# A change to a kernel

A Trainium2 kernel in raw Bass. Each change is traced through the code before it is run; then its result is given, and at the end why.

## The inputs

From the reference program:

~~~python
kernel_name = 'mk_hybrid_d2_jaxref_r4_5d9b63'
~~~

The reference program's inputs, by name, type and shape:

~~~text
L0_attn_a_x: float32 [8, 512, 256]
L0_attn_a_W_q: float32 [256, 256]
L0_attn_a_W_k: float32 [256, 256]
L0_attn_a_W_v: float32 [256, 256]
L0_attn_a_W_o: float32 [256, 256]
L0_attn_a_W_down_kv: float32 [256, 64]
L0_attn_a_W_up_k: float32 [64, 256]
L0_attn_a_W_up_v: float32 [64, 256]
L0_attn_b_Wqkv: float32 [256, 768]
L0_attn_b_Wo: float32 [256, 256]
L0_ffn_Wg: float32 [256, 256]
L0_ffn_bg: float32 [256]
L0_ffn_We: float32 [8, 256, 256]
L0_ffn_be: float32 [8, 256]
L1_attn_a_qkv_w: float32 [768, 256]
L1_attn_a_out_w: float32 [256, 256]
L1_attn_a_out_b: float32 [256]
L1_attn_b_w_dk: float32 [256, 128]
L1_attn_b_b_dk: float32 [128]
L1_attn_b_w_dv: float32 [256, 128]
L1_attn_b_b_dv: float32 [128]
L1_attn_b_w_uk: float32 [128, 256]
L1_attn_b_b_uk: float32 [256]
L1_attn_b_w_uv: float32 [128, 256]
L1_attn_b_b_uv: float32 [256]
L1_attn_b_w_o: float32 [256, 256]
L1_attn_b_b_o: float32 [256]
L1_ffn_Wr: float32 [256, 8]
L1_ffn_W1: float32 [8, 256, 1024]
L1_ffn_W2: float32 [8, 1024, 256]
~~~

## The kernel

This version passes the check below. Parts that the changes do not touch are left out, as marked.

~~~python
from contextlib import ExitStack
import numpy as np
import concourse.bass as bass
from concourse import mybir
F32, BF16, F16 = mybir.dt.float32, mybir.dt.bfloat16, mybir.dt.float16
I32, U32 = mybir.dt.int32, mybir.dt.uint32
ALU, ACT, AX = mybir.AluOpType, mybir.ActivationFunctionType, mybir.AxisListType
P = 128
NB, S, D = 8, 512, 256
H, HD = 16, 16
E = 8
F = 1024
# ... lines 13 to 30 left out
RANK_TILES = 8
HALF_W = 2 * F
X_SCALE, W1_TOP, W2_TOP = 16.0, 4.0, 16384.0
XPLACES = 3
RANKED = [range(0, 1), range(1, 2), range(2, 4), range(4, 6), range(6, 8)]
def dispatch(pool, g, rows, xe, tiles, scattered, paced_by=None):
    for n, i in enumerate(tiles):
        if paced_by:
            pool.wait_ge(paced_by, n + 1)
        pool.indirect_dma_start(out=xe, out_offset=bass.IndirectOffsetOnAxis(ap=g["slot"][:, i:i + 1], axis=0),
                                in_=rows[:, i, :], in_offset=None, bounds_check=xe.shape[0] - 1,
                                oob_is_err=False).then_inc(scattered, 16)
def routed_small(nc, g, ins, results):
# ... lines 44 to 46 left out
    with ExitStack() as ctx:
# ... lines 48 to 56 left out
        we, be = sb("we", [P, 2, E * D], F32), sb("be", [P, E * D], F32)
# ... lines 58 to 78 left out
        slots_ready, te_ready = sem("slots_ready"), sem("tile_experts_ready")
        scattered = [sem(f"dispatched{h}") for h in range(2)]
# ... lines 81 to 93 left out
        def _(pool):
# ... lines 95 to 97 left out
            for h in range(2):
                pool.wait_ge(slots_ready, h + 1)
                dispatch(pool, g, XN, xe[h], range(HALF_TILES * h, HALF_TILES * h + HALF_TILES), scattered[h],
# ... lines 101 to 106 left out
        def _(sp):
            sp.dma_start(wg[:, :, :], ins["wg"]).then_inc(gate_loaded, 16)
            sp.dma_start(bg[:, :], ins["bg"]).then_inc(gate_loaded, 16)
            def load(n):
                half, rows = place(n)
                if n % EXPERT_TILES == 0:
                    sp.wait_ge(scattered[half], 16 * HALF_TILES)
# ... lines 114 to 129 left out
        def _(pe):
# ... lines 131 to 150 left out
            def count(h):
                pe.wait_ge(oh_ready, h + 1)
                flat = ohb[:, :, :].rearrange("p t e -> p (t e)")
                pe.matmul(psR[:, :, :].rearrange("p t e -> p (t e)"), g["before"][:, :], flat, start=True,
                          stop=True).then_inc(counted, 1)
                pe.matmul(psC[:, :, :].rearrange("p t e -> p (t e)"), g["ones"][:, :], flat, start=True,
                          stop=True).then_inc(counted, 1)
# ... lines 158 to 174 left out
            for q in range(1, NQ):
                turn_normal(q)
                score(q - 1)
                if q == NQ // 2 + 1:
                    count(0)
            score(NQ - 1)
            pe.wait_ge(l_taken, 2 * NQ)
            count(1)
# ... lines 183 to 193 left out
        def _(act):
# ... lines 195 to 205 left out
            def exps(q):
                for t in range(4):
                    i = 4 * q + t
                    act.wait_ge(top_done, i * 3 + 4 - t % 2)
                    if i >= 2:
                        act.wait_ge(exp_done, i - 1)
                    act.activation(ex[:, t % 2, :], lg[:, i // 2 % 4, t % 2, :], ACT.Exp, bias=ntop[:, i:i + 1],
                                   accum_out=sums[:, i:i + 1]).then_inc(exp_done, 1)
# ... lines 214 to 222 left out
            for q in range(NQ):
# ... lines 224 to 227 left out
                exps(q)
# ... lines 229 to 233 left out
        def _(dve):
# ... lines 235 to 262 left out
            def slots(h):
# ... lines 264 to 284 left out
                dve.tensor_copy(slot[:, ts], rank[:, :]).then_inc(slots_ready, 1)
# ... lines 286 to 315 left out
class Results:
# ... lines 317 to 323 left out
    def gather(self, pool, q, paced_by=None, start=0):
        g = self.g
        for n, i in enumerate(range(4 * q, 4 * q + 4)):
# ... lines 327 to 358 left out
def routed_large(nc, g, ins, last_layer):
    X, XN, slot, rows = g["X"], g["XN"], g["slot"], g["rows"]
    token = TOKEN_LAST if last_layer else TOKEN
    to = ins["out"] if last_layer else g["next_rows"]
    WIDTH = D if last_layer else D + 2
    MV, RSTD, con = g["MV"], g["RSTD"], g["con"]
    GT = RANK_TILES
    FC = F // P
    QT = CAP // P
    with ExitStack() as ctx:
# ... lines 369 to 376 left out
        TOPS, SPREAD = slice(2 * GT * E, 2 * GT * E + P), slice(2 * GT * E + P, 2 * GT * E + P + 2)
        wg, xnT = sb("wg", [P, 2, 32], F32), sb("xnT", [P, 2, 2, S], F32)
        lgT = sb("lgT", [P, 2, P], F32)
        lg, rk = sb("lg", [P, NT, E], F32), sb("rk", [P, GT, E], F32)
        over = sb("over", [P, GT, E], F32)
        ohb = sb("ohb", [P, GT, E], BF16)
        tots, incs = ({n: sb(f"{of}{n}", [P, E, n + 1], F32) for n in (4, GT)} for of in ("tot", "inc"))
        resets = {4: con["resets_carry4"], GT: con["resets_carry"]}
# ... lines 385 to 391 left out
            power, inverse, wscale = sb("power", [P, 2], F32), sb("inverse", [P, 2], F32), sb("wscale", [P, 2, 2], F32)
            ones2 = sb("ones2", [2, P], F32)
        xin, xT = sb("xin", [P, XPLACES, QT, ROW_W], F32), sb("xT", [P, 2, 2, 2, S], F16)
        xnn, gate = sb("xnn", [P, 2, QT, D], F32), sb("gate", [P, 2, QT], F32)
        hT = sb("hT", [P, 2, FC, S], F16)
        y, st = sb("y", [P, 2, QT, D + 2], F32), sb("st", [P, QT, 6], F32)
        scattered, slots_ready = sem("scattered"), sem("slots_ready")
        gate_loaded, root, rstd_done, xn_ready = sem("gate_loaded"), sem("root"), sem("rstd_done"), sem("xn_ready")
        n_ready, n_taken = sem("normal_turned"), sem("normal_taken")
        wg_cleared, s_ready, s_taken = sem("gate_cleared"), sem("scores_ready"), sem("scores_taken")
        l_ready, l_taken = sem("logits_ready"), sem("logits_taken")
        oh_ready, counted, steps = sem("one_hot_ready"), sem("counted"), sem("steps")
        shifted, exp_done, gated = sem("shifted"), sem("exp_done"), sem("gated")
        w_loaded = [sem(f"w_loaded{i}") for i in range(2)]
        x_loaded = [sem(f"x_loaded{i}") for i in range(XPLACES)]
        sent = [sem(f"sent{i}") for i in range(2)]
        kept, xnn_ready = sem("kept"), sem("tokens_normal")
        y_added, y_stats, y_done = sem("y_added"), sem("y_stats"), sem("y_done")
        t_ready, t_taken = sem("t_ready"), sem("t_taken")
        h_ready, y_ready = sem("h_ready"), sem("y_ready")
        x_high, h_high, h_taken = sem("x_high"), sem("h_high"), sem("h_taken")
        gates_scaled = sem("gates_scaled")
        w_tops, tops_turned, tops_masked, tops_spread = (sem(n) for n in ("w_tops", "tops_turned", "tops_masked",
                                                                          "tops_spread"))
        scales_ready, w_high, w_scaled = sem("scales_ready"), sem("w_high"), sem("w_scaled")
        w_first, w_split, ones2_set = sem("w_first"), sem("w_split"), sem("ones2_set")
        w_kept = [sem(f"w_kept{i}") for i in range(2)]
        block = ctx.enter_context(nc.Block())
        def tiles_of(n):
            return slice(4 * RANKED[n][0], 4 * RANKED[n][-1] + 4)
        def piece(of, k):
            return of[:, k // 2, k % 2 * HALF_W // 2:(k % 2 + 1) * HALF_W // 2]
        def low_part(eng, e, k, done):
            p = e % 2
            eng.wait_ge(w_high, 4 * e + k + 1)
            eng.wait_ge(w_scaled, 4 * e + k + 1)
            eng.tensor_tensor(piece(w16[:, p, 1], k), piece(w32[:, p], k), piece(w16[:, p, 0], k), ALU.subtract).then_inc(
                done, 1)
        @block.gpsimd
        def _(pool):
            if not last_layer:
                pool.memset(ones2[:, :], 1.0).then_inc(ones2_set, 1)
            pool.memset(wg[:, :, :], 0.0).then_inc(wg_cleared, 1)
            pool.wait_ge(g["cleared"], 16 * g["clears"])
            for n in range(len(RANKED)):
                pool.wait_ge(slots_ready, n + 1)
                dispatch(pool, g, rows, g["cap_xe"], range(NT)[tiles_of(n)], scattered)
            pool.wait_ge(kept, 16 * NB)
            for e in range(E):
                if not last_layer and e + 1 < E:
                    for k in range(4):
                        low_part(pool, e + 1, k, w_split)
                for t in range(QT):
                    pool.wait_ge(y_added if last_layer else y_done, e * QT + (t + 1))
                    pool.indirect_dma_start(
                        out=to, out_offset=bass.IndirectOffsetOnAxis(ap=xin[:, e % XPLACES, t, token:token + 1].bitcast(I32), axis=0),
                        in_=y[:, e % 2, t, 0:WIDTH], in_offset=None, bounds_check=T - 1, oob_is_err=False).then_inc(
                            sent[e % 2], 16)
        @block.sync
        def _(sp):
            def weights(e, p):
                if last_layer:
                    sp.dma_start(w16[:, p], g["w_parts"][e]).then_inc(w_loaded[p], 16)
                    return
                sp.dma_start(w32[:, p, 0, :].rearrange("p (c f) -> p c f", c=2), ins["w1"][e]).then_inc(w_loaded[p], 16)
                sp.dma_start(w32[:, p, 1, :].rearrange("p (f d) -> p f d", d=D), ins["w2"][e]).then_inc(w_loaded[p], 16)
            def keep_parts(e, p):
                if e == 0:
                    sp.wait_ge(w_first, 4)
                else:
                    sp.wait_ge(w_split, 4 * e)
                sp.dma_start(g["w_parts"][e], w16[:, p]).then_inc(w_kept[p], 16)
            def tokens(e):
                place, before = e % XPLACES, e - XPLACES
                if before >= 0:
                    sp.wait_ge(sent[before % 2], 16 * QT * (before // 2 + 1))
                sp.dma_start(xin[:, place, :, :], g["cap_xe"][e * CAP:(e + 1) * CAP, :].rearrange(
                    "(q p) d -> p q d", p=P)).then_inc(x_loaded[place], 16)
            sp.wait_ge(wg_cleared, 1)
            sp.dma_start(wg[:, :, 0:E], ins["wg"]).then_inc(gate_loaded, 16)
# ... lines 472 to 477 stand in the diff
            for e in range(XPLACES):
                tokens(e)
            if last_layer:
# ... lines 481 to 488 stand in the diff
                    if e + 2 < E:
                        weights(e + 2, e % 2)
                    if XPLACES <= e + 2 < E:
                        tokens(e + 2)
                for p in range(2):
                    sp.wait_ge(w_kept[p], 16 * (E // 2))
            sp.wait_ge(kept, 16 * NB)
            for p in range(2):
                sp.wait_ge(sent[p], 16 * QT * (E // 2))
        @block.tensor
        def _(pe):
            def turn_normal(q):
                pe.wait_ge(xn_ready, 4 * q + 4)
                for c in range(2):
                    if q:
                        pe.wait_ge(n_taken, 2 * q + (c - 1))
                    for t in range(4):
                        last = pe.transpose(psT[:, c, t * P:(t + 1) * P], XN[:, 4 * q + t, c * P:(c + 1) * P], g["ident"][:, :])
                    last.then_inc(n_ready, 1)
            def score(q):
                pe.wait_ge(n_taken, 2 * q + 2)
                if q >= 2:
                    pe.wait_ge(s_taken, q - 1)
                for c in range(2):
                    for t in range(4):
                        last = pe.matmul(psY[32 * t:32 * t + 32, q % 2, 0:P], wg[:, c, :], xnT[:, q % 2, c, t * P:(t + 1) * P],
                                         start=(c == 0), stop=(c == 1))
                last.then_inc(s_ready, 1)
            def turn_scores(q):
                pe.wait_ge(s_taken, q + 1)
                if q >= 2:
                    pe.wait_ge(l_taken, q - 1)
                pe.transpose(psY[:, q % 2, P:2 * P], lgT[:, q % 2, :], g["ident"][:, :]).then_inc(l_ready, 1)
            def count(n):
                width = 4 * len(RANKED[n]) * E
                pe.wait_ge(oh_ready, n + 1)
                flat = ohb[:, 0:width // E, :].rearrange("p t e -> p (t e)")
                pe.matmul(psS[:, 0:width], g["before"][:, :], flat, start=True, stop=True).then_inc(counted, 1)
                pe.matmul(psS[:, width:2 * width], g["ones"][:, :], flat, start=True, stop=True).then_inc(counted, 1)
            def turn_tops(e):
                pe.wait_ge(w_tops, 2 * e + 2)
                pe.transpose(psS[0:2, TOPS], wtop[:, e % 2, :], g["ident"][:, :]).then_inc(tops_turned, 1)
            def spread_tops(e):
                if e == 0:
                    pe.wait_ge(ones2_set, 1)
                pe.wait_ge(tops_masked, e + 1)
                pe.matmul(psS[:, SPREAD], ones2[:, :], diag[:, :], start=True, stop=True).then_inc(tops_spread, 1)
            turn_normal(0)
            pe.wait_ge(gate_loaded, 16)
            score(0)
            for q in range(NB):
# ... lines 540 to 550 stand in the diff
                for c in range(2):
                    if not (isinstance(n, int) and n == 0):
                        pe.wait_ge(t_taken, n * 2 + (c - 1))
                    for t in range(QT):
                        last = pe.transpose(psT[:, c, t * P:(t + 1) * P], xnn[:, p, t, c * P:(c + 1) * P], g["ident"][:, :])
                    last.then_inc(t_ready, 1)
            PRODUCTS = ((0, 0), (0, 1), (1, 0))
            def inner(j, p):
                n = j * 2 + p
                if last_layer:
                    pe.wait_ge(w_loaded[p], j * 16 + 16)
                elif n == 0:
                    pe.wait_ge(w_first, 4)
                else:
                    pe.wait_ge(w_split, 4 * n)
                pe.wait_ge(t_taken, n * 2 + 2)
                for f in range(FC):
                    if n * FC + f >= 3:
                        pe.wait_ge(h_taken, n * FC + f - 2)
                    for c in range(2):
                        for wp, xp in PRODUCTS:
                            last = pe.matmul(psH[:, (n * FC + f) % 3, :], w1s[p][wp][:, c, f * P:(f + 1) * P],
                                             xT[:, p, xp, c, :], start=(c + wp + xp == 0), stop=(c + wp == 2))
                    last.then_inc(h_ready, 1)
            def outer(j, p):
                n = j * 2 + p
                if n == 0:
                    pe.wait_ge(l_taken, NB)
                pe.wait_ge(h_taken, n * FC + FC)
                for t in range(QT):
                    if not (n == 0 and t < 2):
                        pe.wait_ge(y_added, n * QT + (t - 1))
                    for f in range(FC):
                        for hp, wp in PRODUCTS:
                            last = pe.matmul(psY[:, t % 2, 0:D], hT[:, hp, f, t * P:(t + 1) * P], w2s[p][wp][:, f, :],
                                             start=(f + hp + wp == 0), stop=(f + hp == FC))
                    last.then_inc(y_ready, 1)
                    if not last_layer and n + 2 < E and t >= 2:
                        (turn_tops if t == 2 else spread_tops)(n + 2)
            if not last_layer:
                for e in range(2):
                    turn_tops(e)
                    spread_tops(e)
            turn(0, 0)
            def pair(j, more):
                inner(j, 0)
                turn(j, 1)
                outer(j, 0)
                inner(j, 1)
                if more:
                    turn(j + 1, 0)
                outer(j, 1)
            pair(0, True)
            for j in range(1, E // 2 - 1):
                pair(j, True)
            pair(E // 2 - 1, False)
        @block.scalar
        def _(act):
            act.activation(RSTD[:, 1, :], MV[:, :, 1], ACT.Sqrt, bias=g["eps"][:, :]).then_inc(root, 1)
            def exps(n):
                some = over[:, 0:4 * len(RANKED[n]), :]
                act.wait_ge(shifted, n + 1)
                act.activation(some, some, ACT.Exp).then_inc(exp_done, 1)
            for q in range(NB):
                for c in range(2):
                    act.wait_ge(n_ready, 2 * q + (c + 1))
# ... lines 617 to 629 stand in the diff
                    act.activation(xT[:, n % 2, 0, c, :], psT[:, c, :], ACT.Copy, scale=X_SCALE).then_inc(x_high, 1)
            def high_part(e, k):
                p = e % 2
                if k == 0:
                    act.wait_ge(scales_ready, e + 1)
                    if e >= 2:
                        act.wait_ge(y_ready, (e - 1) * QT)
                        act.wait_ge(w_kept[p], 16 * (e // 2))
                act.activation(piece(w16[:, p, 0], k), piece(w32[:, p], k), ACT.Copy,
                               scale=wscale[:, p, k // 2:k // 2 + 1]).then_inc(w_high, 1)
            def scaled(e, k):
                p = e % 2
                act.activation(piece(w32[:, p], k), piece(w32[:, p], k), ACT.Copy,
                               scale=wscale[:, p, k // 2:k // 2 + 1]).then_inc(w_scaled, 1)
            if not last_layer:
                for k in range(4):
                    high_part(0, k)
                    scaled(0, k)
            take(0)
            for n in range(E):
                for f in range(FC):
                    act.wait_ge(h_ready, n * FC + (f + 1))
                    if n and f == 0:
                        act.wait_ge(y_ready, n * QT)
                    act.activation(hT[:, 0, f, :], psH[:, (n * FC + f) % 3, :], ACT.Relu).then_inc(h_high, 1)
                    if not last_layer and n + 1 < E:
                        (high_part if f % 2 == 0 else scaled)(n + 1, f // 2)
                if n + 1 < E:
                    take(n + 1)
        @block.vector
        def _(dve):
            done = [0]
            def link(ins_):
                done[0] += 1
                ins_.then_inc(steps, 1)
                dve.wait_ge(steps, done[0])
            def over_experts(ap, n):
                return ap.unsqueeze(2).to_broadcast([P, n, E])
            def over_tiles(ap, n):
                return ap.unsqueeze(1).to_broadcast([P, n, E])
            def normalise(q):
                for i in range(4 * q, 4 * q + 4):
                    dve.tensor_scalar(XN[:, i, :], X[:, i, :], MV[:, i, 0:1], RSTD[:, 0, i:i + 1], ALU.subtract,
                                      ALU.mult).then_inc(xn_ready, 1)
            def logits(q):
                dve.wait_ge(l_ready, q + 1)
                dve.tensor_copy(lg[:, 4 * q:4 * q + 4, :], psY[:, q % 2, P:2 * P].rearrange(
                    "p (t e) -> p t e", t=4)[:, :, 0:E]).then_inc(l_taken, 1)
            def one_hot(n):
                ts, m = tiles_of(n), 4 * len(RANKED[n])
                dve.wait_ge(l_taken, RANKED[n][-1] + 1)
                link(dve.tensor_reduce(top[:, ts], lg[:, ts, :], AX.X, ALU.max))
                dve.tensor_tensor(over[:, 0:m, :], lg[:, ts, :], over_experts(top[:, ts], m), ALU.subtract).then_inc(shifted, 1)
                link(dve.tensor_tensor(rk[:, 0:m, :], lg[:, ts, :], over_experts(top[:, ts], m), ALU.is_ge))
                link(dve.tensor_tensor(rk[:, 0:m, :], rk[:, 0:m, :], over_tiles(con["down8"], m), ALU.mult))
                link(dve.tensor_reduce(best[:, ts], rk[:, 0:m, :], AX.X, ALU.max))
                dve.tensor_tensor(ohb[:, 0:m, :], over_tiles(con["down8"], m), over_experts(best[:, ts], m),
                                  ALU.is_equal).then_inc(oh_ready, 1)
                link(dve.tensor_scalar(base[:, ts], best[:, ts], -float(CAP), float(CAP * E), ALU.mult, ALU.add))
                if n:
                    before = 4 * len(RANKED[n - 1])
                    link(dve.tensor_copy(tots[m][:, :, 0:1], incs[before][:, :, before:before + 1]))
            def slots(n):
                ts, m = tiles_of(n), 4 * len(RANKED[n])
                tot, inc = tots[m], incs[m]
                dve.wait_ge(exp_done, n + 1)
                link(dve.tensor_reduce(sums[:, ts], over[:, 0:m, :], AX.X, ALU.add))
                dve.reciprocal(rows[:, ts, GATE], sums[:, ts]).then_inc(gated, 1)
                dve.wait_ge(counted, 2 * n + 2)
                link(dve.tensor_copy(tot[:, :, 1:m + 1], psS[:, m * E:2 * m * E].rearrange("p (t e) -> p e t", e=E)))
                link(dve.tensor_tensor_scan(inc[:, :, :].rearrange("p e t -> p (e t)"), resets[m],
                                            tot[:, :, :].rearrange("p e t -> p (e t)"), 0.0, ALU.mult, ALU.add))
                link(dve.tensor_tensor(tot[:, :, :], inc[:, :, :], tot[:, :, :], ALU.subtract))
                link(dve.tensor_tensor(rk[:, 0:m, :], psS[:, 0:m * E].rearrange("p (t e) -> p t e", e=E),
                                       tot[:, :, 1:m + 1].rearrange("p e t -> p t e"), ALU.add))
                link(dve.tensor_tensor(rk[:, 0:m, :], rk[:, 0:m, :], ohb[:, 0:m, :], ALU.mult))
                link(dve.tensor_reduce(rank[:, ts], rk[:, 0:m, :], AX.X, ALU.add))
                link(dve.tensor_scalar(keep[:, ts], rank[:, ts], float(CAP), BIG, ALU.is_ge, ALU.mult))
                link(dve.tensor_tensor(rank[:, ts], rank[:, ts], base[:, ts], ALU.add))
                dve.wait_ge(gated, n + 1)
                dve.tensor_tensor(slot[:, ts], rank[:, ts], keep[:, ts], ALU.add).then_inc(slots_ready, 1)
# ... lines 711 to 715 left out
            link(dve.memset(tots[4 * len(RANKED[0])][:, :, 0:1], 0.0))
# ... lines 717 to 721 left out
            for n, batches in enumerate(RANKED):
                for q in batches:
                    logits(q)
                    if q == batches[-1]:
# ... lines 726 to 729 left out
            def normal_tokens(e):
                p, x = e % 2, e % XPLACES
                dve.wait_ge(x_loaded[x], e // XPLACES * 16 + 16)
# ... lines 733 to 774 left out
            def outputs(n):
                p = n % 2
                for t in range(QT):
# ... lines 778 to 782 left out
                    dve.scalar_tensor_tensor(y[:, p, t, 0:D], psY[:, t % 2, 0:D], gate[:, p, t:t + 1],
                                             xin[:, n % XPLACES, t, 0:D],
# ... lines 785 to 829 left out
         "before": sb("before", [P, P], BF16), "ones": sb("ones", [P, P], BF16),
# ... lines 831 to 877 left out
def prepare(nc, g, w, folded):
# ... lines 879 to 883 left out
    with ExitStack() as ctx:
        X, MV = g["X"], g["MV"]
        before = ctx.enter_context(nc.sbuf_tensor("before_f", [P, P], F32))
# ... lines 887 to 907 left out
        def _(sp):
            def load_tokens(batches):
                for q in batches:
                    sp.dma_start(X[:, 4 * q:4 * q + 4, :], w["x"][q]).then_inc(x_loaded[q], 16)
            for (grp, names), batches in zip(groups.items(), (range(2), range(2, 5), range(5, NB))):
                for n in names:
                    sp.dma_start(t[n][tuple(slice(None) for _ in SHAPES[n])], w[n]).then_inc(loaded[grp], 16)
                load_tokens(batches)
# ... lines 916 to 920 left out
            for i, n in enumerate(BANKS):
# ... lines 922 to 929 left out
        def _(pe):
            pe.wait_ge(loaded["a"], 16 * len(groups["a"]))
            for i, n in enumerate(("wkT", "wvT")):
# ... lines 933 to 955 left out
            for i, (up, b) in enumerate((("uk", "bdk"), ("uv", "bdv"))):
# ... lines 957 to 994 left out
            dve.tensor_copy(g["before"][:, :], before[:, :])
def mha_layer(nc, g, ins, decay, scale, project_q, biased, aside=(), results=None):
# ... lines 997 to 1069 left out
    with ExitStack() as ctx:
# ... lines 1071 to 1391 left out
        def _(act):
# ... lines 1393 to 1436 left out
            for i, (o, c, v) in enumerate(CHAINS):
# ... lines 1438 to 1700 left out
def single_head_layer(nc, g, ins, results):
# ... lines 1702 to 1704 left out
    with ExitStack() as ctx:
# ... lines 1706 to 1821 left out
        def _(act):
# ... lines 1823 to 1839 left out
            def exps(b, qt):
                n = b * 4 + qt
                W = (qt + 1) * P
                act.wait_ge(nm_done, n + 1)
                if not (isinstance(n, int) and n < 2):
                    act.wait_ge(p_ready, n - 1)
                if not (isinstance(n, int) and n < 4):
                    act.wait_ge(rec_done, n - 3)
                act.activation(pr[:, qt % 2, 0:W], sc[:, qt % 2, 0:W], ACT.Exp, bias=nm[:, qt:qt + 1], scale=scale,
                               accum_out=total[:, qt:qt + 1]).then_inc(exp_done, 1)
# ... lines 1850 to 1858 left out
            exps(0, 0)
            exps(0, 1)
            def body(b, p, last=False):
# ... lines 1862 to 1867 left out
                exps(b, 2)
                take_probs(b, 1)
                ahead(2)
                exps(b, 3)
# ... lines 1872 to 1876 left out
                if not last:
                    exps(b + 1, 0)
                    exps(b + 1, 1)
# ... lines 1880 to 2067 left out
~~~

## The check

Each version is built for the chip and then run in the instruction-level simulator with its race detector on. The run must end, and the outputs must be finite and agree with the reference within bounds. A version can fail by a data race, a semaphore race, a deadlock, NaN or inf, wrong values, a read of memory that it has not written, or a refusal by the build. The simulator fills memory that was never written with NaN and refuses most reads of bytes that still belong to an earlier tile.

## Change 1, to the kernel above

~~~diff
--- before.py
+++ after.py
@@ -472,6 +472,7 @@
             for p in range(2):
                 weights(p, p)
             for q in range(NB):
+                sp.wait_ge(slots_ready, 1 + next(n for n, batches in enumerate(RANKED) if q in batches))
                 keep_rows = to[4 * q * P:(4 * q + 4) * P, :].rearrange("(t p) d -> p t d", p=P)
                 sp.dma_start(keep_rows, rows[:, 4 * q:4 * q + 4, 0:WIDTH]).then_inc(kept, 16)
             sp.wait_ge(scattered, 16 * NT)
@@ -481,8 +482,8 @@
                 for e in range(2, E):
                     sp.wait_ge(y_ready, (e - 2) * QT + QT)
                     weights(e, e % 2)
-                    if e >= XPLACES:
-                        tokens(e)
+                    if e + 1 < E:
+                        tokens(e + 1)
             else:
                 for e in range(E):
                     keep_parts(e, e % 2)
@@ -540,11 +541,11 @@
                 if q + 1 < NB:
                     turn_normal(q + 1)
                 turn_scores(q)
+                for n, batches in enumerate(RANKED):
+                    if q == batches[-1]:
+                        count(n)
                 if q + 1 < NB:
                     score(q + 1)
-                for n, batches in enumerate(RANKED):
-                    if q == min(batches[-1] + (len(batches) > 1), NB - 1):
-                        count(n)
             def turn(j, p):
                 n = j * 2 + p
                 pe.wait_ge(xnn_ready, n * QT + QT)
@@ -617,13 +618,14 @@
                     if c == 0 and q >= 2:
                         act.wait_ge(s_ready, q - 1)
                     act.copy(xnT[:, q % 2, c, :], psT[:, c, :]).then_inc(n_taken, 1)
+                for n, batches in enumerate(RANKED):
+                    if q == batches[-1] + 1:
+                        exps(n)
                 act.wait_ge(s_ready, q + 1)
                 if q >= 2:
                     act.wait_ge(l_ready, q - 1)
                 act.copy(lgT[:, q % 2, :], psY[:, q % 2, 0:P]).then_inc(s_taken, 1)
-                for n, batches in enumerate(RANKED):
-                    if q == min(batches[-1] + 1, NB - 1):
-                        exps(n)
+            exps(len(RANKED) - 1)
             def take(n):
                 for c in range(2):
                     act.wait_ge(t_ready, n * 2 + (c + 1))
~~~

### Trace

1. The hunks, in order.
 - SP keep loop: adds a wait on `slots_ready` before each `keep_rows` DMA; touches `rows`, `to`, `kept`.
 - SP last-layer loop: `tokens(e)` becomes `tokens(e + 1)`; touches `xin`, `x_loaded`, `sent`.
 - PE: `count(n)` moves to the batch end and ahead of `score(q + 1)`; touches `psS`, `ohb`, `psY`, `oh_ready`, `counted`.
 - ACT: `exps(n)` moves ahead of the `s_ready` wait, with the last call after the loop; touches `over`, `shifted`, `exp_done`.

2. Keep loop values. With `RANKED` sizes 1,1,2,2,2, q=0..7 gives waits 1,2,3,3,4,4,5,5. The final `tensor_tensor` of `slots(n)` increments once per rank group, so 5 is reached. Can SP now block something that `slots` needs? The SP work ahead of the loop includes `wg` and `weights(p, p)`; what follows is the `scattered` wait, which needs only Pool dispatch. Pool waits `kept` only after all its dispatches. No cycle comes from this wait.

3. Operands of the keep DMA are unchanged, and it now starts later. `kept` still reaches 16*8 before Pool's scatters into `to`. The wait is a lower bound on one producer's count, so a later increment cannot satisfy it early.

4. Token loop, last layer. Initially tokens 0,1,2 are loaded. e=2 loads 3, e=3 loads 4, e=6 loads 7, e=7 loads none. Each of 0..7 is loaded once.
 - e=2: place 0, `before`=0, wait `sent[0] >= 16*QT`.
 - e=3: place 1, `before`=1, `sent[1] >= 16*QT`.
 - e=6: place 1, `before`=4, `sent[0] >= 16*QT*3`.

5. Does dropping the later `y_ready` wait expose `xin`? Readers of the old place are `normal_tokens`, `outputs` and Pool's offset read. Pool sends only after `y_added` for that expert, which `outputs` raises on the DVE, and `sent` closes Pool's read. So the `sent` wait inside `tokens` covers reuse by itself. The y reuse wait that would keep expert 2's sends off `sent[0]` is not among the printed lines of `outputs`; this wait is the same as before, only issued earlier.

6. Can the earlier `sent` wait starve a weight load? `weights(3, 1)` now stands behind `tokens(3)`, which needs expert 0 scattered; `weights(7, 1)` stands behind `tokens(7)`, which needs expert 4. Expert e-3 uses weights loaded long before e. No circular need.

7. PE first trip, q=0: `turn_normal(1)`, `turn_scores(0)`, `count(0)`, `score(1)`. `count(0)` waits `oh_ready >= 1`; `one_hot(0)` needs `l_taken >= 1`, from `logits(0)`, from `l_ready` 1, raised by the `turn_scores(0)` already issued. `score(1)` is not in that chain.

8. PE q=1: `count(1)` needs `one_hot(1)`. `one_hot` overwrites `over` and `ohb`, and reads `incs[before]`, all used by `slots(0)`, so the DVE must run `slots(0)` first; the exact call lines are left out. `slots(0)` needs `exp_done` 1 and `counted` 2. ACT runs `exps(0)` in q=1 straight after the `xnT` copies, whose `turn_normal(1)` PE issued at q=0. `shifted` 1 comes from `one_hot(0)`. No cycle.

9. Middle: `count(2)` at q=3 needs `exps(1)`, at ACT q=2; `count(3)` at q=5 needs `exps(2)`, at ACT q=4. Last: `count(4)` at q=7 needs `exps(3)`, at ACT q=6. `exps(4)` follows the ACT loop, after the q=7 `lgT` copy, which PE needs for `turn_scores(7)`. Ranges end at 0,1,3,5,7, so `batches[-1] + 1` is 1,2,4,6,8: calls 0..3 occur once each, call 4 once outside. If `slots(n)` instead followed `one_hot(n)` at once, `exps(n)` and `count(n)` still need only work already issued.

10. `psS` overwrite: does `count(n)` hit columns that `slots(n-1)` still reads? The largest span is 2*64=128 fp32 columns, short of `TOPS`. `oh_ready` n+1 follows the linked reads of `slots(n-1)` on the DVE, and `link` waits for completion. Both matmuls use `start=True`; clearing the bank's bits is harmless, as the Trainium skill's PSUM page says data stay, and no group is open there.

11. `psY`: `score(q + 1)` only moves later, its waits unchanged. At batch ends it also follows `logits(q)`, an added order. `over`: in-place `exps` starts after `shifted` and ends before `slots` through `exp_done`. `lgT` still waits `l_ready` q-1.

12. Forecast: no fault found. The riskiest new access is the earlier `count(n)` write to `psS`, closed by `pe.wait_ge(oh_ready, n + 1)`; residual doubt lies in the left-out DVE call order. The version should pass.

Verdict before the run: it passes the check (chance of passing: 88 in 100).

### Result

The version passed the check. It also gave the right result on a Trainium2 chip.

## Why change 1 passed

A near version failed with a semaphore race:

~~~text
SemaphoreRace: Pool (I-27388) increments semaphore 109:experts3x_scattered from 128 to 144 and is not ordered after SP (I-27684)'s wait for it >= 128, which can be met by Pool (I-27362) (incremented it to 16), Pool (I-27365) (incremented it to 32), Pool (I-27368) (incremented it to 48), Pool (I-27371) (incremented it to 64), Pool (I-27375) (incremented it to 80), Pool (I-27378) (incremented it to 96), Pool (I-27381) (incremented it to 112), Pool (I-27384) (incremented it to 128) and also by Pool (I-27365) (incremented it to 32), Pool (I-27368) (incremented it to 48), Pool (I-27371) (incremented it to 64), Pool (I-27375) (incremented it to 80), Pool (I-27378) (incremented it to 96), Pool (I-2 [cut]
~~~

From that version to this one:

~~~diff
--- before.py
+++ after.py
@@ -473,5 +473,5 @@
                 weights(p, p)
             for q in range(NB):
-                sp.wait_ge(scattered, 16 * GT * q)
+                sp.wait_ge(slots_ready, 1 + next(n for n, batches in enumerate(RANKED) if q in batches))
                 keep_rows = to[4 * q * P:(4 * q + 4) * P, :].rearrange("(t p) d -> p t d", p=P)
                 sp.dma_start(keep_rows, rows[:, 4 * q:4 * q + 4, 0:WIDTH]).then_inc(kept, 16)
~~~

The easiest place to break was the new gate before each `keep_rows` DMA. `sp.wait_ge(slots_ready, ...)` asks for 1,2,3,3,4,4,5,5. Only the last `tensor_tensor` of `slots(n)` increments that semaphore, by 1 per group, all on VectorE, which the Trainium skill's PSUM page calls strict FIFO. So reaching n means groups 0 to n-1 are done, and 5 is attainable.

The near version waited on `scattered` at `16 * GT * q`; with `GT = RANK_TILES` = 8, q=1 gives 128, the value in the message. `dispatch` sends one DMA per tile, each adding 16 to that one semaphore, with further DMAs in flight. The message shows the increment from 128 to 144 unordered after SP's wait, and that different increments can meet it. The skill's DMA page gives the rule: DMAs in flight together on one semaphore finish independently, so a partial count names no DMA. Here nothing orders the later increments after the wait or after the ones it counted, so only the total is safe, and the kept `sp.wait_ge(scattered, 16 * NT)` uses it. By the code, `tiles_of` covers 32 tiles, so `scattered` ends at 512, while q=5 would have asked for 640: a hang as well (not run).

The wait is not needed for the data: the passing kernel sent `keep_rows` without it.

The trace in hindsight. The forecast was right. Steps 2 and 3 decided it: the waits 1,2,3,3,4,4,5,5 and the reachable 5 recount correctly. Step 3's reason is thin, though: "one producer's count" would also describe `scattered`, fed by Pool alone; what matters is that VectorE instructions complete in order and DMAs do not. Step 12 named `psS` as riskiest, whereas the near version broke at the SP wait.

Steps 5, 8, 9 and 10 rested on left-out DVE lines. Step 9's "need only work already issued" also assumes `normalise(1)` precedes `slots(0)`, since `exps(0)` follows copies that need `turn_normal(1)`. The result settles these doubts in the check: no cycle, no race on `psS`, and no race on the earlier `sent` waits.

To carry over. When a change adds a mid-stream wait, check whether the awaited increments come from in-order compute instructions or from several DMAs sharing one semaphore, where a partial count is safe only if each later increment is ordered after the wait or after the increments it counted. Also compare the largest value waited for with the total ever added.
